# A change to a kernel

A Trainium2 kernel in raw Bass. Each change is traced through the code before it is run; then its result is given, and at the end why.

## The inputs

From the reference program:

~~~python
kernel_name = 'mk_vit_tower_d1_tok_img1024_r4_b50127'
~~~

The reference program's inputs, by name, type and shape:

~~~text
x: float32 [64, 3, 96, 96]
L0_tok_W: float32 [256, 768]
L0_tok_b: float32 [256]
L0_tok_class_token: float32 [1, 1, 256]
L0_tok_pos_embedding: float32 [1, 37, 256]
L0_attn_Wq: float32 [256, 256]
L0_attn_bq: float32 [256]
L0_attn_Wk: float32 [256, 256]
L0_attn_bk: float32 [256]
L0_attn_Wv: float32 [256, 256]
L0_attn_bv: float32 [256]
L0_attn_Wo: float32 [256, 256]
L0_attn_bo: float32 [256]
L0_attn_R: float32 [16, 16]
L0_ffn_rms_w: float32 [256]
L0_ffn_gate_w: float32 [8, 256]
L0_ffn_W1: float32 [8, 256, 1024]
L0_ffn_b1: float32 [8, 1024]
L0_ffn_W2: float32 [8, 1024, 256]
L0_ffn_b2: float32 [8, 256]
~~~

## The kernel

This version passes the check below. Parts that the changes do not touch are left out, as marked.

~~~python
from contextlib import ExitStack
import concourse.bass as bass
from concourse import mybir
F32 = mybir.dt.float32
F32R = mybir.dt.float32r
I32 = mybir.dt.int32
ALU = mybir.AluOpType
ACT = mybir.ActivationFunctionType
AX = mybir.AxisListType
P = 128
IMGS, N = 64, 37
T = IMGS * N
NT = -(-T // P)
D = 256
KD = D // P
PIX = 768
KP = PIX // P
HD = 16
GI = 8
NG = IMGS // GI
GC = GI * N
SL = 64
NE, FF = 8, 1024
KF = FF // P
KS = KF // 2
NS = (T + NE * (P - 1)) // P
LN_EPS, RMS_EPS, Z_EPS = 1e-5, 1e-6, 1e-8
KB = 1024
def pipeline(eng, n, skew, body, first=None, by=2, start=0):
    lo = first or (skew + 1 + by) // by * by
    hi = n // by * by
    for i in range(start, lo):
        body(i, i % by)
    with eng.Fori(lo // by, hi // by) as j:
        for u in range(by):
            body(by * j + u, u)
    for i in range(hi, n + skew):
        body(i, i % by)
def inside(i, n):
    return not isinstance(i, int) or 0 <= i < n
def after(eng, sem, count):
    if not isinstance(count, int) or count > 0:
        eng.wait_ge(sem, count)
def settle(eng, sem, count, settled, value):
    if not isinstance(count, int):
        eng.wait_ge(settled, value)
    eng.wait_ge(sem, count)
def vit_kernel(nc, xin, w_all, Rm, tok_b, cls_tok, pos, small_d, bo, W1, b1, W2, b2, consts, ids, out):
    with ExitStack() as ctx:
        def at(name, shape, dt, offset):
            return nc.alloc_sbuf_tensor_at(name, shape, dt, offset=offset)
        def sem(name):
            return ctx.enter_context(nc.semaphore(name))
        arena_bytes = 212832
        base = -(-nc.sbuf_base // 32) * 32
        ctx.enter_context(nc.sbuf_tensor("arena", [P, arena_bytes // 4], F32))
        class Region:
            def __init__(self, start, end):
                self.at, self.end = start, end
            def put(self, name, shape, dt):
                size = 4
                for s in shape[1:]:
                    size *= s
                size = -(-size // 32) * 32
                t = at(name, shape, dt, base + self.at)
                self.at += size
                assert self.at <= self.end, (name, self.at, self.end)
                return t
        EB = 4 * (KD * FF + KF * D)
        wff = at("wff", [P, NE, KD * FF + KF * D], F32, base)
        WEMB = KP * D
        WQKV = 3 * KD * D
        top0 = NE * EB
        low = Region(0, 2 * EB)
        wemb_hi = low.put("wemb_hi", [P, KP, D], F32R)
        wemb_lo = low.put("wemb_lo", [P, KP, D], F32R)
        x_raw = [low.put(f"x_raw{p}", [P, KP + 1, P], F32) for p in range(2)]
        x_hi = [low.put(f"x_hi{p}", [P, KP + 1, P], F32R) for p in range(2)]
        xhat = [low.put(f"xhat{p}", [P, D], F32) for p in range(2)]
        mid = Region(2 * EB, 5 * EB)
        xn_hi = mid.put("xn_hi", [P, KD, NT * P], F32R)
        xn_lo = mid.put("xn_lo", [P, KD, NT * P], F32R)
        vt1 = mid.put("vt1", [P, KD, GI, SL], F32)
        s_sb = mid.put("s_sb", [P, KD, GC], F32)
        late1 = Region(6 * EB, top0)
        w_raw = late1.put("w_raw", [P, WEMB + WQKV + KD * D], F32)
        x_lo = [late1.put(f"x_lo{p}", [P, KP, P], F32R) for p in range(2)]
        x_raw += [late1.put(f"x_raw{p}", [P, KP + 1, P], F32) for p in range(2, 4)]
        tab_raw = late1.put("tab_raw", [P, D], F32)
        tab_add = late1.put("tab_add", [P, D], F32)
        tab = late1.put("tab", [P, D], F32R)
        tab_tmp = late1.put("tab_tmp", [P, D], F32R)
        late2 = Region(6 * EB, top0)
        outT = late2.put("outT", [P, KD, NT * P], F32)
        kv_sb = late2.put("kv_sb", [P, 2, 2, 4 * P], F32)
        vt = [late2.put("vt0", [P, KD, GI, SL], F32), vt1]
        top = Region(top0, arena_bytes)
        cst = top.put("cst", [P, 5 * P + 2], F32)
        ident, mask = cst[:, 0:P], cst[:, P:2 * P]
        upper, ones = cst[:, 2 * P:3 * P], cst[:, 3 * P:4 * P]
        iota = cst[:, 4 * P:5 * P]
        valid = cst[:, 5 * P:5 * P + 1]
        id1 = top.put("id1", [P, NT], F32)
        small = top.put("small", [P, (3 + 1 + NE) * KD], F32)
        b_c = small[:, 0:3 * KD].rearrange("p (a k) -> p a k", k=KD)
        rms_c = small[:, 3 * KD:4 * KD]
        gate_sb = small[:, 4 * KD:].rearrange("p (k e) -> p k e", k=KD)
        b1_c = top.put("b1_c", [P, NE, KF], F32)
        eps_ln = top.put("eps_ln", [P, 1], F32)
        eps_n = top.put("eps_n", [P, 1], F32)
        eps_z = top.put("eps_z", [P, 1], F32)
        gate_rms = top.put("gate_rms", [P, KD, NE], F32)
        upper_r = top.put("upper_r", [P, P], F32R)
        unit = top.put("unit", [P, NE * NT], F32)
        mr = top.put("mr", [P, NT, 2], F32)
        std = top.put("std", [P, 2], F32)
        rstd = top.put("rstd", [P, 2], F32)
        mvt = [top.put(f"mvt{p}", [P, 2], F32) for p in range(2)]
        bn = [top.put(f"bn{p}", [P, 6], F32) for p in range(2)]
        gidx = top.put("gidx", [P, NS], I32)
        sidx = top.put("sidx", [P, NS], I32)
        slot_score = top.put("slot_score", [P, NS], F32)
        gi = [top.put(f"gi{p}", [P, 1], I32) for p in range(2)]
        si = [top.put(f"si{p}", [P, 1], I32) for p in range(2)]
        spare = top.put("spare", [P, 1], F32)
        e_tile = top.put("e_tile", [P, NS], I32)
        t19_0 = top.put("t19_0", [P, NT], F32)
        t19_1 = top.put("t19_1", [P, NT], F32)
        t19_2 = top.put("t19_2", [P, NT], F32)
        h_start = top.at
        h_tok = top.put("h_tok", [P, NT, D], F32)
        bias_start = top.at
        w1_s = [top.put(f"w1_s{p}", [P, KD, FF], F32) for p in range(2)]
        w2_hi = [top.put(f"w2_hi{p}", [P, KS, D], F32R) for p in range(2)]
        w2_lo = [top.put(f"w2_lo{p}", [P, KS, D], F32R) for p in range(2)]
        b2_bc = top.put("b2_bc", [P, NE, D], F32)
        work_start = top.at
        ph2 = Region(bias_start, work_start)
        wq_hi = ph2.put("wq_hi", [P, 3, KD, D], F32R)
        wq_lo = ph2.put("wq_lo", [P, 3, KD, D], F32R)
        blk = ph2.put("blk", [P, P], F32)
        r_hi = ph2.put("r_hi", [P, P], F32R)
        r_lo = ph2.put("r_lo", [P, P], F32R)
        q_hi = ph2.put("q_hi", [P, KD, GC], F32R)
        q_lo = ph2.put("q_lo", [P, KD, GC], F32R)
        k_hi = ph2.put("k_hi", [P, KD, GC], F32R)
        k_lo = ph2.put("k_lo", [P, KD, GC], F32R)
        kp = [ph2.put(f"kp{p}", [P, KD, GI, SL], F32) for p in range(2)]
        s_q = ph2.put("s_q", [P, KD, GC], F32)
        work = Region(work_start, arena_bytes)
        wo_hi = work.put("wo_hi", [P, KD, D], F32R)
        wo_lo = work.put("wo_lo", [P, KD, D], F32R)
        bo_split = work.put("bo_split", [P, D], F32R)
        ones_r = work.put("ones_r", [P, P], F32R)
        work2 = Region(work.at, arena_bytes)
        rbd_raw = ph2.put("rbd_raw", [P, P], F32)
        bo_raw = work2.put("bo_raw", [P, D], F32)
        bo_tmp = work2.put("bo_tmp", [P, D], F32R)
        kv_t = [work2.put(f"kv_t{r}", [P, 4 * P], F32) for r in range(2)]
        qp = [work2.put("qp0", [P, KD, GC], F32), mid.put("qp1", [P, KD, GC], F32)]
        s_k = ph2.put("s_k", [P, KD, GC], F32)
        work3 = Region(work.at, arena_bytes)
        oh = [(ph2 if p < 2 else work3).put(f"oh{p}", [P, KD, P], F32R) for p in range(4)]
        ol = [(ph2 if p < 2 else work3).put(f"ol{p}", [P, KD, P], F32R) for p in range(4)]
        late3 = Region(6 * EB + 4 * KD * NT * P, top0)
        g_tok = [late3.put(f"g_tok{p}", [P, D], F32) for p in range(2)]
        gT = [late3.put(f"gT{p}", [P, KD, P], F32) for p in range(2)]
        R = NE * NT
        rw = Region(work_start, arena_bytes)
        sp_hot = rw.put("sp_hot", [P, NT, P], F32R)
        rr = Region(h_start, bias_start)
        first_max = rw.put("first_max", [P, NE, NT], F32)
        onehot = rw.put("onehot", [P, NE, NT], F32R)
        rt1 = rw.put("rt1", [P, NE, NT], F32)
        rt2 = rw.put("rt2", [P, NE, NT], F32)
        tot = rw.put("tot", [P, NE, NT], F32)
        mx = rw.put("mx", [P, NT], F32)
        t19 = [t19_0, t19_1, t19_2] + [rw.put(f"t19_{i}", [P, NT], F32) for i in range(3, 6)]
        slot_i = rw.put("slot_i", [P, NT], I32)
        st_i = rw.put("st_i", [P, NT], I32)
        sp_i = rw.put("sp_i", [P, NT], I32)
        t8 = [rw.put(f"t8_{i}", [P, NE], F32) for i in range(6)]
        t8i = rw.put("t8i", [P, NE], I32)
        t26 = [rw.put(f"t26_{i}", [P, NS], F32) for i in range(3)]
        cmp26 = rw.put("cmp26", [P, NS, NE], F32)
        st_hot = rr.put("st_hot", [P, NT, NS], F32)
        sc_hi = rw.put("sc_hi", [P, NT], F32R)
        payload = rr.put("payload", [P, NT, 3, NS], F32R)
        ffn_a, ffn_b = Region(h_start, bias_start), Region(work_start, arena_bytes)
        act_f = [ffn_a.put(f"act_f{p}", [P, KF, P], F32) for p in range(2)]
        act_hi = [ffn_a.put(f"act_hi{p}", [P, KS, P], F32R) for p in range(2)]
        act_lo = [ffn_b.put(f"act_lo{p}", [P, KS, P], F32R) for p in range(2)]
        xT = [ffn_b.put(f"xT{p}", [P, KD, P], F32) for p in range(2)]
        row = [ffn_b.put(f"row{p}", [P, D + 2], F32) for p in range(2)]
        h2c = [ffn_b.put(f"h2c{p}", [P, D], F32) for p in range(2)]
        x_sb = ffn_b.put("x_sb", [P, D], F32)
        o_sb = ffn_b.put("o_sb", [P, D], F32)
        bank = [ctx.enter_context(nc.psum_tensor(f"bank{i}", [P, 2, 512], F32)) for i in range(4)]
        def bk(i):
            return bank[i // 2][:, i % 2, :]
        rows_d = nc.dram_tensor("rows_scratch", [NT * P, D + 2], F32).ap()
        out_rows = out.rearrange("b n d -> (b n) d")
        s = {}
        for name in (
            "w_in0 w_in1 w_rest_in tab_in cst_in zeroed w_emb_hi w_emb_lo w_hi w_split tab_sum tab_hi tab_done blk_done rbd_zero r_in "
            "x_in0 x_in1 x_in2 x_in3 x_hi_ready x_lo_ready emb_half emb_mm h_ready bn_done var_ready std_ready rstd_ready xhat_ready "
            "xhat_T xn_hi_ready xn_lo_ready tail_zero bo_hi bo_ready "
            "v_mm q_mm k_mm v_ready q_hi_ready q_lo_ready sq_ready k_hi_ready k_lo_ready sk_ready fq_mm fk_mm "
            "qp_ready kp_ready pair_T pair_ready kv_mm kv_ready z_ready s_mm o_mm s_copied out_ready "
            "oh_ready ol_ready wo_mm h2_bn h2_mv h2_std h2_rstd h2_kept mr_saved g_ready h2_saved gate_done gT_mm gT_ready logits_mm "
            "rt rt_act rt_pe st_hot_ready hot_ready hot_mm payload_ready payload_pool gather_table tables "
            "wff_in bias_in "
            "gi_ready si_ready row_in0 row_in1 x_ready row_copied x_T xT_ready w1_a w1_b w2_hi_ready w2_lo_ready s1_mm pre_act act_ready act_hi_ready act_lo_ready s2_mm b2_added o_ready "
            "o_saved"
        ).split():
            s[name] = sem(name)
        S = type("S", (), s)
        x_in = [S.x_in0, S.x_in1, S.x_in2, S.x_in3]
        row_in = [S.row_in0, S.row_in1]
        block = ctx.enter_context(nc.Block())
        PIECES = {NT - 3: 2, NT - 2: 0, NT - 1: 1, NT: 3}
        def piece(wq, wo, c):
            return wq[:, c, :, :].rearrange("p k d -> p (k d)") if c < 3 else wo[:].rearrange("p k d -> p (k d)")
        CST = 16 * 6
        WO_BANK = (0, 1, 5, 6)
        W2S = KD * FF + (KF - KS) * D
        HB = KP // 2
        @block.sync
        def _(sp):
            def load_x(i, p):
                after(sp, S.x_lo_ready, 2 * (i - 3))
                sp.dma_start(x_raw[p][:], xin[bass.ds(i, 1)].rearrange("a p k t -> (a p) k t")
                             if not isinstance(i, int) else xin[i]).then_inc(x_in[p], 16)
            wh = HB * D
            sp.dma_start(w_raw[:, 0:wh], w_all[:, 0:wh]).then_inc(S.w_in0, 16)
            load_x(0, 0)
            sp.dma_start(w_raw[:, wh:WEMB], w_all[:, wh:WEMB]).then_inc(S.w_in1, 16)
            for o in (0, 64):
                sp.dma_start(tab_raw[o:o + N, :], pos[0]).then_inc(S.tab_in, 16)
                sp.dma_start(tab_add[o:o + 1, :], cls_tok[0]).then_inc(S.tab_in, 16)
                sp.dma_start(tab_add[o + 1:o + N, :], tok_b[None, :].broadcast_to([N - 1, D])).then_inc(S.tab_in, 16)
            load_x(1, 1)
            load_x(2, 2)
            sp.dma_start(cst[:], consts).then_inc(S.cst_in, 16)
            load_x(3, 3)
            sp.dma_start(small[:], small_d).then_inc(S.cst_in, 16)
            sp.dma_start(id1[:], ids).then_inc(S.cst_in, 16)
            sp.dma_start(b1_c[:], b1).then_inc(S.cst_in, 16)
            for o in (0, 64):
                sp.dma_start(bo_raw[o:o + 1, :], bo[None, :]).then_inc(S.cst_in, 16)
            sp.dma_start(w_raw[:, WEMB:], w_all[:, WEMB:]).then_inc(S.w_rest_in, 16)
            sp.wait_ge(S.rbd_zero, 1)
            for h in range(P // HD):
                sp.dma_start(rbd_raw[h * HD:(h + 1) * HD, h * HD:(h + 1) * HD], Rm).then_inc(S.r_in, 16)
            with sp.Fori(1, NT // 4) as j:
                for p in range(4):
                    load_x(4 * j + p, p)
            for i in range(NT // 4 * 4, NT):
                load_x(i, i % 4)
            def load_expert(e, done):
                sp.dma_start(wff[:, e, 0:KD * FF].rearrange("p (k f) -> p k f", k=KD),
                             W1[e].rearrange("(k p) f -> p k f", p=P)).then_inc(done, 16)
                sp.dma_start(wff[:, e, KD * FF:].rearrange("p (k d) -> p k d", k=KF),
                             W2[e].rearrange("(k p) d -> p k d", p=P)).then_inc(done, 16)
            sp.wait_ge(S.xn_lo_ready, NT)
            load_expert(0, S.wff_in)
            load_expert(1, S.wff_in)
            load_expert(5, S.wff_in)
            sp.wait_ge(S.out_ready, NG)
            for e in range(2, 5):
                load_expert(e, S.wff_in)
            for c in range(5):
                i, n = 4 * c, min(4, NT - 4 * c)
                sp.wait_ge(S.h2_kept, i + n)
                sp.dma_start(rows_d[i * P:(i + n) * P, 0:D].rearrange("(i p) d -> p i d", p=P),
                             h_tok[:, i:i + n, :]).then_inc(S.h2_saved, 16)
            sp.wait_ge(S.g_ready, NT)
            sp.dma_start(rows_d[:, D:].rearrange("(i p) d -> p i d", p=P), mr[:]).then_inc(S.mr_saved, 16)
            sp.dma_start(b2_bc[:], b2[None].broadcast_to([P, NE, D])).then_inc(S.bias_in, 16)
            sp.wait_ge(S.logits_mm, NT)
            for e in range(6, NE):
                load_expert(e, S.wff_in)
        @block.gpsimd
        def _(pool):
            nc.gpsimd.memset(rbd_raw[:], 0.0).then_inc(S.rbd_zero, 1)
            for p in range(2):
                nc.gpsimd.memset(kp[p][:, :, :, N:], 0.0).then_inc(S.zeroed, 1)
            nc.gpsimd.memset(vt[1][:, :, :, N:], 0.0).then_inc(S.zeroed, 1)
            nc.gpsimd.memset(eps_ln[:], LN_EPS).then_inc(S.zeroed, 1)
            nc.gpsimd.memset(eps_n[:], RMS_EPS * LN_EPS)
            nc.gpsimd.memset(spare[:], 0.0)
            nc.gpsimd.memset(unit[:], 1.0)
            nc.gpsimd.memset(eps_z[:], Z_EPS).then_inc(S.zeroed, 1)
            def body(i, p):
                for h in range(2):
                    settle(pool, S.x_hi_ready, 2 * i + h + 1, S.cst_in, CST)
                    after(pool, S.emb_mm if h else S.emb_half, i - 1)
                    ks = slice(h * HB, h * HB + HB)
                    nc.gpsimd.tensor_tensor(x_lo[p % 2][:, ks, :], x_raw[p][:, ks, :], x_hi[p % 2][:, ks, :].bitcast(F32),
                                            ALU.subtract).then_inc(S.x_lo_ready, 1)
            pipeline(pool, NT, 0, body, by=4)
            pool.wait_ge(S.xn_lo_ready, NT)
            nc.gpsimd.memset(vt[0][:, :, :, N:], 0.0).then_inc(S.tail_zero, 1)
            nc.gpsimd.memset(outT[:, :, T:], 0.0).then_inc(S.tail_zero, 1)
            def low_out(i, p):
                settle(pool, S.oh_ready, i + 1, S.cst_in, CST)
                after(pool, S.wo_mm, i - 3)
                nc.gpsimd.tensor_tensor(ol[p][:], outT[:, :, bass.ds(i * P, P)], oh[p][:].bitcast(F32),
                                        ALU.subtract).then_inc(S.ol_ready, 1)
            pipeline(pool, NT, 0, low_out, by=4)
            pool.wait_ge(S.st_hot_ready, 1)
            for c, val in ((0, id1[:]), (2, t19_2[:])):
                nc.gpsimd.tensor_tensor(payload[:, :, c, :], st_hot[:], val[:, :, None].broadcast_to([P, NT, NS]),
                                        ALU.mult).then_inc(S.payload_pool, 1)
            pool.wait_ge(S.h2_saved, 16 * 5)
            pool.wait_ge(S.mr_saved, 16)
            def gather(t, p):
                pool.wait_ge(S.gather_table, 1)
                after(pool, S.x_ready, t - 1)
                after(pool, S.row_copied, t - 1)
                after(pool, row_in[p], 16 * (t // 2))
                nc.gpsimd.tensor_copy(gi[p][:], gidx[:, bass.ds(t, 1)]).then_inc(S.gi_ready, 1)
                pool.wait_ge(S.gi_ready, t + 1)
                nc.gpsimd.tensor_tensor(spare[:], spare[:], spare[:], ALU.add)
                nc.gpsimd.indirect_dma_start(
                    row[p][:], None, rows_d, bass.IndirectOffsetOnAxis(ap=gi[p][:, 0:1], axis=0)
                ).then_inc(row_in[p], 16)
            def scatter(t, p):
                if isinstance(t, int):
                    pool.wait_ge(S.tables, 1)
                settle(pool, S.o_ready, t + 1, S.tables, 1)
                after(pool, S.o_saved, 16 * t)
                nc.gpsimd.tensor_copy(si[p][:], sidx[:, bass.ds(t, 1)]).then_inc(S.si_ready, 1)
                pool.wait_ge(S.si_ready, t + 1)
                nc.gpsimd.tensor_tensor(spare[:], spare[:], spare[:], ALU.add)
                nc.gpsimd.indirect_dma_start(
                    out_rows, bass.IndirectOffsetOnAxis(ap=si[p][:, 0:1], axis=0), o_sb[:], None,
                    bounds_check=T - 1, oob_is_err=False).then_inc(S.o_saved, 16)
            def body4(t, p):
                if inside(t, NS):
                    gather(t, p)
                if inside(t - 2, NS):
                    settle(pool, S.act_hi_ready, t - 2 + 1, S.gather_table, 1)
                    after(pool, S.s2_mm, t - 2 - 1)
                    nc.gpsimd.tensor_tensor(act_lo[p][:], act_f[p][:, KF - KS:, :], act_hi[p][:].bitcast(F32),
                                            ALU.subtract).then_inc(S.act_lo_ready, 1)
                if inside(t - 3, NS):
                    scatter(t - 3, 1 - p)
            pipeline(pool, NS, 3, body4)
            pool.wait_ge(S.o_saved, 16 * NS)
        @block.scalar
        def _(act):
            def w_half(h):
                act.wait_ge(S.w_in1 if h else S.w_in0, 16)
                nc.scalar.copy(wemb_hi[:, h * HB:(h + 1) * HB, :].rearrange("p k d -> p (k d)"),
                               w_raw[:, h * HB * D:(h + 1) * HB * D]).then_inc(S.w_emb_hi, 1)
            w_half(0)
            def body(i, p):
                if inside(i, NT):
                    act.wait_ge(x_in[p], 16 * (i // 4 + 1))
                    for h in range(2):
                        after(act, S.emb_mm if h else S.emb_half, i - 1)
                        ks = slice(HB, KP + 1) if h else slice(0, HB)
                        nc.scalar.copy(x_hi[p % 2][:, ks, :], x_raw[p][:, ks, :]).then_inc(S.x_hi_ready, 1)
                    if isinstance(i, int) and i == 0:
                        w_half(1)
                    if isinstance(i, int) and i == 1:
                        act.wait_ge(S.zeroed, 5)
                j = i - 2
                if inside(j, NT):
                    act.wait_ge(S.var_ready, j + 1)
                    nc.scalar.activation(std[:, p % 2:p % 2 + 1], mvt[p % 2][:, 1:2], ACT.Sqrt,
                                         bias=eps_ln[:, 0:1]).then_inc(S.std_ready, 1)
                j = i - 3
                if inside(j, NT):
                    act.wait_ge(S.xhat_T, j + 1)
                    nc.scalar.copy(xn_hi[:, :, bass.ds(j * P, P)],
                                   bk(3 - p % 2)[:, 0:D].rearrange("p (k t) -> p k t", k=KD)).then_inc(S.xn_hi_ready, 1)
                if isinstance(i, int) and i in PIECES:
                    act.wait_ge(S.w_rest_in, 16)
                    c = PIECES[i]
                    nc.scalar.copy(piece(wq_hi, wo_hi, c), w_raw[:, WEMB + c * KD * D:WEMB + (c + 1) * KD * D]).then_inc(S.w_hi, 1)
                    if c == 3:
                        act.wait_ge(S.r_in, 16 * (P // HD))
                        nc.scalar.mul(r_hi[:], rbd_raw[:], 0.25).then_inc(S.w_hi, 1)
            pipeline(act, NT, 3, body, 4, 4)
            def proj(g, mm, pair, hi, hi_ready, sq, sq_ready, bias_row, free):
                act.wait_ge(mm, g + 1)
                after(act, free, g)
                for m in range(KD):
                    ins = nc.scalar.activation(hi[:, m, :], bank[pair][:, m, 0:GC], ACT.Identity,
                                               bias=b_c[:, bias_row, m:m + 1])
                ins.then_inc(hi_ready, 1)
                for m in range(KD):
                    ins = nc.scalar.activation(sq[:, m, :], bank[pair][:, m, 0:GC], ACT.Square,
                                               bias=b_c[:, bias_row, m:m + 1])
                ins.then_inc(sq_ready, 1)
            def pairs(g, js):
                for j in js:
                    act.wait_ge(S.pair_T, 4 * g + j + 1)
                    after(act, S.kv_mm, 4 * g + j - 1)
                    nc.scalar.copy(kv_t[j % 2][:], bk(6 + j % 2)).then_inc(S.pair_ready, 1)
            def residual(i, p):
                q = p % 2
# ... lines 405 to 452 left out
            act.wait_ge(S.rt, 3)
            nc.scalar.activation(rt2[:], rt1[:], ACT.Exp).then_inc(S.rt_act, 1)
            def body4(i, p):
                q = 1 - p
# ... lines 457 to 467 left out
                def silu(t):
                    if inside(t, NS):
                        act.wait_ge(S.pre_act, t + 1)
                        nc.scalar.activation(act_f[p][:], act_f[p][:], ACT.Silu).then_inc(S.act_ready, 1)
                        act.wait_ge(S.act_ready, t + 1)
                        after(act, S.s2_mm, t - 1)
                        nc.scalar.copy(act_hi[p][:], act_f[p][:, KF - KS:, :]).then_inc(S.act_hi_ready, 1)
                def rows(t):
                    if inside(t, NS):
                        act.wait_ge(S.x_T, t + 1)
                        after(act, S.s1_mm, t - 1)
                        for k in range(KD):
                            ins = nc.scalar.mul(xT[q][:, k, :], bk(6)[:, k * P:(k + 1) * P], rms_c[:, k:k + 1])
                        ins.then_inc(S.xT_ready, 1)
# ... lines 482 to 487 left out
        def _(dve):
            V = nc.vector
# ... lines 490 to 547 left out
            dve.wait_ge(S.bo_hi, 1)
            V.tensor_copy(bo_split[0:1, :], bo_raw[0:1, :])
            V.tensor_copy(bo_tmp[64:65, :], bo_raw[64:65, :]).then_inc(S.bo_hi, 1)
            dve.wait_ge(S.bo_hi, 2)
            V.tensor_tensor(bo_split[64:65, :], bo_raw[64:65, :], bo_tmp[64:65, :].bitcast(F32),
                            ALU.subtract).then_inc(S.bo_ready, 1)
            def low_part(g, pair, bias_row, hi, hi_ready, other, lo, lo_ready, free):
                dve.wait_ge(hi_ready, g + 1)
                dve.wait_ge(other, g + 1)
                after(dve, free, g)
                for m in range(KD):
                    ins = V.scalar_tensor_tensor(lo[:, m, :], bank[pair][:, m, 0:GC], b_c[:, bias_row, m:m + 1],
                                                 hi[:, m, :].bitcast(F32), ALU.add, ALU.subtract)
                ins.then_inc(lo_ready, 1)
            def mask_kv(g, p, half_i):
                dve.wait_ge(S.kv_mm, 4 * g + 2 * half_i + 2)
                after(dve, S.o_mm, g)
                for u in range(2):
                    ins = V.tensor_tensor(kv_sb[:, half_i, u, :].rearrange("p (a c) -> p a c", a=4),
                                          bk(4 + u).rearrange("p (a c) -> p a c", a=4),
                                          mask[:, None, :].broadcast_to([P, 4, P]), ALU.mult)
                ins.then_inc(S.kv_ready, 1)
# ... lines 570 to 616 left out
            def it(x):
                return x[:, None, :].broadcast_to([P, NE, NT])
            def ex(x):
                return x[:, :, None].broadcast_to([P, NE, NT])
# ... lines 621 to 623 left out
            def r(name, ins):
                done[name] = len(done) + 1
                ins.then_inc(S.rt, 1)
            def need(name):
                dve.wait_ge(S.rt, done[name])
# ... lines 629 to 632 left out
            need("max")
            r("is_max", V.tensor_tensor(first_max[:], logit_ei, it(mx), ALU.is_equal))
            r("below", V.tensor_tensor(rt1[:], logit_ei, it(mx), ALU.subtract))
            prio = iota[:, NE:0:-1]
            need("is_max")
            r("prio", V.tensor_tensor(first_max[:], first_max[:], ex(prio), ALU.mult))
            need("prio")
            r("first", V.tensor_reduce(t19[0][:], first_max[:].rearrange(tiles_last), AX.X, ALU.max))
            need("first")
            r("onehot", V.tensor_tensor(onehot[:], it(t19[0]), ex(prio), ALU.is_equal))
            need("onehot")
            r("valid", V.tensor_scalar(onehot[:, :, NT - 1], onehot[:, :, NT - 1].bitcast(F32), valid, None, ALU.mult))
            dve.wait_ge(S.rt_act, 1)
            r("sum", V.tensor_reduce(t19[1][:], rt2[:].rearrange(tiles_last), AX.X, ALU.add))
            dve.wait_ge(S.rt_pe, 1)
            r("tot", V.tensor_copy(tot[:].rearrange("p e i -> p (e i)"), bk(6)[:, 0:R]))
            need("sum")
            r("score", V.reciprocal(t19[1][:], t19[1][:]))
            need("tot")
            r("scan", V.tensor_tensor_scan(rt1[:].rearrange(flat), unit[:], tot[:].rearrange(flat), 0.0,
                                           ALU.mult, ALU.add))
            need("score")
            r("score_valid", V.tensor_scalar(t19[1][:, NT - 1:NT], t19[1][:, NT - 1:NT], valid, None, ALU.mult))
            need("scan")
            r("before", V.tensor_tensor(tot[:], rt1[:], tot[:], ALU.subtract))
            need("score_valid")
            r("score_hi", V.tensor_copy(sc_hi[:], t19[1][:]))
            need("before")
            r("tokens", V.tensor_tensor(t8[0][:], rt1[:, :, NT - 1], tot[:, :, 0], ALU.subtract))
            need("tokens")
            r("rank", V.tensor_tensor(rt1[:].rearrange(flat), bk(5)[:, 0:R], tot[:].rearrange(flat), ALU.add))
            r("round", V.tensor_scalar(t8i[:], t8[0][:], float(P - 1), None, ALU.add))
            r("score_lo", V.tensor_tensor(t19_2[:], t19[1][:], sc_hi[:].bitcast(F32), ALU.subtract))
            need("round")
            r("shift", V.tensor_scalar(t8i[:], t8i[:], 7, None, ALU.arith_shift_right))
            need("shift")
            r("tiles", V.tensor_copy(t8[1][:], t8i[:]))
            need("tiles")
            r("ends", V.tensor_tensor_scan(t8[2][:], unit[:, 0:NE], t8[1][:], 0.0, ALU.mult, ALU.add))
            need("ends")
            r("starts", V.tensor_tensor(t8[3][:], t8[2][:], t8[1][:], ALU.subtract))
            need("starts")
            r("offset", V.scalar_tensor_tensor(t8[4][:], t8[3][:], float(P), tot[:, :, 0], ALU.mult, ALU.subtract))
            need("offset")
            r("slots", V.tensor_tensor(rt1[:], rt1[:], ex(t8[4]), ALU.add))
            need("slots")
            r("own", V.tensor_tensor(rt1[:], rt1[:], onehot[:].bitcast(F32), ALU.mult))
            need("own")
            r("slot", V.tensor_reduce(t19[3][:], rt1[:].rearrange(tiles_last), AX.X, ALU.add))
            need("slot")
            r("slot_i", V.tensor_copy(slot_i[:], t19[3][:]))
# ... lines 684 to 695 left out
            for a, b in ((0, NT // 2), (NT // 2, NT)):
                V.tensor_tensor(sp_hot[:, a:b, :], iota[:, None, :].broadcast_to([P, b - a, P]),
                                t19[5][:, a:b, None].broadcast_to([P, b - a, P]), ALU.is_equal).then_inc(S.hot_ready, 1)
                if a == 0:
                    dve.wait_ge(S.st_hot_ready, 1)
                    V.tensor_tensor(payload[:, :, 1, :], st_hot[:], sc_hi[:].bitcast(F32)[:, :, None].broadcast_to([P, NT, NS]),
                                    ALU.mult).then_inc(S.payload_ready, 1)
            r("passed", V.tensor_tensor(cmp26[:], iota[:, 0:NS, None].broadcast_to([P, NS, NE]),
                                        t8[2][:, None, :].broadcast_to([P, NS, NE]), ALU.is_ge))
            need("passed")
            r("e", V.tensor_reduce(t26[0][:], cmp26[:], AX.X, ALU.add))
            need("e")
            r("e_tile", V.tensor_scalar(e_tile[:], t26[0][:], float(NE - 1), None, ALU.min))
            dve.wait_ge(S.hot_mm, NT)
            V.tensor_scalar(gidx[:], bk(7)[:, 0:NS], -1.0, 0.0, ALU.add, ALU.max).then_inc(S.gather_table, 1)
            r("empty", V.tensor_scalar(t26[1][:], bk(7)[:, 0:NS], 0.0, 4096.0, ALU.is_equal, ALU.mult))
            r("score_part", V.tensor_copy(t26[2][:], bk(7)[:, NS:2 * NS]))
            need("empty")
            r("sidx", V.scalar_tensor_tensor(sidx[:], bk(7)[:, 0:NS], -1.0, t26[1][:], ALU.add, ALU.add))
            need("score_part")
            V.tensor_tensor(slot_score[:], bk(7)[:, 2 * NS:3 * NS], t26[2][:], ALU.add).then_inc(S.tables, 1)
            def body4(i, p):
                q = 1 - p
# ... lines 719 to 724 left out
                if inside(t, NS):
# ... lines 726 to 728 left out
                    V.tensor_tensor(act_f[p][:], bank[p][:].rearrange("p a (b t) -> p (a b) t", t=P),
                                    b1_c[:, bass.ds(e, 1), :].rearrange("p a k -> p (a k)")[:, :, None].broadcast_to([P, KF, P]),
                                    ALU.add).then_inc(S.pre_act, 1)
                    dve.wait_ge(S.w2_hi_ready, t + 1)
# ... lines 733 to 739 left out
                if inside(t, NS):
                    dve.wait_ge(S.s2_mm, t + 1)
                    dve.wait_ge(S.b2_added, t + 1)
                    after(dve, S.o_saved, 16 * t)
                    V.scalar_tensor_tensor(o_sb[:], bk(7)[:, 0:D], slot_score[:, bass.ds(t, 1)], h2c[q][:],
                                           ALU.mult, ALU.add).then_inc(S.o_ready, 1)
                t = i - 1
# ... lines 747 to 750 left out
                if inside(i, NS):
                    dve.wait_ge(row_in[p], 16 * (i // 2 + 1))
                    after(dve, S.x_T, i)
                    V.tensor_scalar(x_sb[:], row[p][:, 0:D], row[p][:, D:D + 1], row[p][:, D + 1:D + 2],
                                    ALU.subtract, ALU.mult).then_inc(S.x_ready, 1)
            dve.wait_ge(S.tables, 1)
# ... lines 757 to 760 left out
        def _(pe):
            def mm(o, lhsT, rhs, first, last):
                return nc.tensor.matmul(o, lhsT, rhs, start=first, stop=last, skip_group_check=True)
            def mm3(o, w, x, first, last):
                mm(o, w[1], x[0], first, False)
                mm(o, w[0], x[1], False, False)
                return mm(o, w[0], x[0], False, last)
            def project(g, which, pair):
                for m in range(KD):
                    for k in range(KD):
                        ins = mm3(bank[pair][:, m, 0:GC],
                                  (wq_hi[:, which, k, m * P:(m + 1) * P], wq_lo[:, which, k, m * P:(m + 1) * P]),
                                  (xn_hi[:, k, bass.ds(g * GC, GC)], xn_lo[:, k, bass.ds(g * GC, GC)]),
                                  k == 0, k == KD - 1)
                return ins
# ... lines 776 to 809 left out
            def feature(pair, hi, lo, sq, between=None):
                for m in range(KD):
                    o = bank[pair][:, m, 0:GC]
                    for n, (w, x) in enumerate(((r_lo, hi), (r_hi, lo), (r_hi, hi), (blk, sq))):
                        ins = mm(o, w[:], x[:, m, :], n == 0, n == 3)
                        if between:
                            between(4 * m + n)
                return ins
            def output(h, ph, n):
                b, m = n // KD, n % KD
                if n == 0:
                    pe.wait_ge(S.kv_ready, 2 * h + 1)
                    pe.wait_ge(S.pair_ready, 4 * h + 4)
                if n == GI:
                    pe.wait_ge(S.kv_ready, 2 * h + 2)
                c = (b // 2 % 2) * 2 * P + m * P
                return mm(bk(6 + m)[:, b * N:(b + 1) * N], kv_sb[:, b // 4, b % 2, c:c + P],
                          qp[ph][:, m, b * N:(b + 1) * N], True, True)
            def pair_T(g, p, j):
                pe.wait_ge(S.kp_ready, g + 1)
                pe.wait_ge(S.v_ready, g + 1)
                after(pe, S.pair_ready, 4 * g + j - 1)
                if j < 2:
                    after(pe, S.out_ready, g)
                o = bk(6 + j % 2)
                for c, buf in enumerate((vt[p], kp[p])):
                    for m in range(KD):
                        ins = nc.tensor.transpose(o[:, (2 * c + m) * P:(2 * c + m + 1) * P], buf[:, m, 2 * j:2 * j + 2, :].rearrange("p b t -> p (b t)"),
                                                  ident)
                ins.then_inc(S.pair_T, 1)
            def pair_kv(g, j):
                pe.wait_ge(S.pair_ready, 4 * g + j + 1)
                if j == 2:
                    pe.wait_ge(S.kv_ready, 2 * g + 1)
                for u in range(2):
                    for m in range(KD):
                        ins = mm(bk(4 + u)[:, ((j % 2) * 2 + m) * P:((j % 2) * 2 + m + 1) * P],
                                 kv_t[j % 2][64 * u:64 * u + N, (2 + m) * P:(3 + m) * P],
                                 kv_t[j % 2][64 * u:64 * u + N, m * P:(m + 1) * P], True, True)
                ins.then_inc(S.kv_mm, 1)
            def residual(i, p):
# ... lines 851 to 874 left out
            def attend(i, p):
# ... lines 876 to 899 left out
                if inside(h, NG):
                    if inside(g, NG):
                        pe.wait_ge(S.v_ready, g + 1)
                    else:
                        pe.wait_ge(S.s_copied, h + 1)
                    pair_kv(h, 0)
# ... lines 906 to 911 left out
                if inside(h, NG):
                    pair_kv(h, 2)
                    pair_kv(h, 3)
                first_half = (lambda n: output(h, ph, n)) if inside(h, NG) else None
                if inside(g, NG):
                    pe.wait_ge(S.k_lo_ready, g + 1)
                    feature(1, k_hi, k_lo, s_k, first_half).then_inc(S.fk_mm, 1)
                else:
                    residual(1, 1)
                    for n in range(GI):
# ... lines 922 to 937 left out
            for i in range(NT):
                if i in (0, NT // 2):
                    pe.wait_ge(S.hot_ready, 1 if i == 0 else 2)
                mm(bk(7)[:, 0:3 * NS], sp_hot[:, i, :], payload[:, i, :, :].rearrange("p c s -> p (c s)"),
                   i == 0, i == NT - 1).then_inc(S.hot_mm, 1)
            def x_T(t, p):
                pe.wait_ge(S.x_ready, t + 1)
                after(pe, S.xT_ready, t)
                for k in range(KD):
                    ins = nc.tensor.transpose(bk(6)[:, k * P:(k + 1) * P], x_sb[:, k * P:(k + 1) * P], ident)
                ins.then_inc(S.x_T, 1)
            def body4(i, p):
# ... lines 950 to 953 left out
                if inside(t, NS):
# ... lines 955 to 957 left out
                    after(pe, S.pre_act, t - 1)
                    for f in range(KF):
                        for k in range(KD):
                            ins = mm(bank[p][:, f // 4, f % 4 * P:(f % 4 + 1) * P], w1_s[p][:, k, f * P:(f + 1) * P],
# ... lines 962 to 966 left out
                if inside(t, NS):
                    e = pe.value_load(e_tile[0:1, bass.ds(t, 1)], min_val=0, max_val=NE - 1)
                    after(pe, S.o_ready, t)
                    pe.wait_ge(S.act_ready, t + 1)
                    for k in range(KF - KS):
                        c = KD * FF + k * D
                        mm(bk(7)[:, 0:D], act_f[q][:, k, :], wff[:, bass.ds(e, 1), c:c + D].rearrange("p a n -> p (a n)"),
                           k == 0, False)
                    pe.wait_ge(S.w2_lo_ready, t + 1)
                    pe.wait_ge(S.act_lo_ready, t + 1)
                    for k in range(KS):
                        ins = mm3(bk(7)[:, 0:D], (act_hi[q][:, k, :], act_lo[q][:, k, :]),
                                  (w2_hi[q][:, k, :], w2_lo[q][:, k, :]), False, k == KS - 1)
                    ins.then_inc(S.s2_mm, 1)
            pe.wait_ge(S.tables, 1)
            pipeline(pe, NS, 3, body4)
def kernel(**inputs):
# ... lines 984 to 987 left out
    def blocks(w):
        k, m = w.shape
        return np.ascontiguousarray(w.reshape(k // P, P, m).transpose(1, 0, 2).reshape(P, -1))
# ... lines 991 to 1005 left out
    consts = np.concatenate([
        np.eye(P, dtype=f), (head[:, None] == head[None, :]).astype(f),
        (np.arange(P)[:, None] < np.arange(P)[None, :]).astype(f), np.ones((P, P), f),
        np.tile(np.arange(P, dtype=f), (P, 1)),
        np.tile((np.arange(P) < T - (NT - 1) * P).astype(f)[:, None], (1, 2))], axis=1)
# ... lines 1011 to 1015 left out
    arrays = {
        "xin": xin, "w_all": w_all, "Rm": inputs["L0_attn_R"], "tok_b": inputs["L0_tok_b"],
        "cls_tok": inputs["L0_tok_class_token"], "pos": inputs["L0_tok_pos_embedding"],
        "small": small, "bo": inputs["L0_attn_bo"],
        "W1": inputs["L0_ffn_W1"], "b1": np.asarray(inputs["L0_ffn_b1"]).reshape(NE, KF, P).transpose(2, 0, 1), "W2": inputs["L0_ffn_W2"], "b2": inputs["L0_ffn_b2"],
        "consts": consts, "ids": ids,
    }
    arrays = {k: np.ascontiguousarray(v) for k, v in arrays.items()}
    nc = bacc.Bacc("TRN2", target_bir_lowering=False, num_devices=1)
    args = [nc.dram_tensor(k, v.shape, mybir.dt.from_np(v.dtype), kind="ExternalInput").ap() for k, v in arrays.items()]
    out = nc.dram_tensor("out", (IMGS, N, D), F32, kind="ExternalOutput").ap()
# ... lines 1027 to 1030 left out
~~~

## The check

Each version is built for the chip and then run in the instruction-level simulator with its race detector on. The run must end, and the outputs must be finite and agree with the reference within bounds. A version can fail by a data race, a semaphore race, a deadlock, NaN or inf, wrong values, a read of memory that it has not written, or a refusal by the build. The simulator fills memory that was never written with NaN and refuses most reads of bytes that still belong to an earlier tile.

## Change 1, to the kernel above

~~~diff
--- before.py
+++ after.py
@@ -22,7 +22,7 @@
 SL = 64
 NE, FF = 8, 1024
 KF = FF // P
-KS = KF // 2
+KS = 5
 NS = (T + NE * (P - 1)) // P
 LN_EPS, RMS_EPS, Z_EPS = 1e-5, 1e-6, 1e-8
 KB = 1024
@@ -154,9 +154,9 @@
         ones_r = work.put("ones_r", [P, P], F32R)
         work2 = Region(work.at, arena_bytes)
         rbd_raw = ph2.put("rbd_raw", [P, P], F32)
-        bo_raw = work2.put("bo_raw", [P, D], F32)
-        bo_tmp = work2.put("bo_tmp", [P, D], F32R)
-        kv_t = [work2.put(f"kv_t{r}", [P, 4 * P], F32) for r in range(2)]
+        bo_raw = ph2.put("bo_raw", [P, D], F32)
+        bo_tmp = ph2.put("bo_tmp", [P, D], F32R)
+        kv_t = [(work2 if r else ph2).put(f"kv_t{r}", [P, 4 * P], F32) for r in range(2)]
         qp = [work2.put("qp0", [P, KD, GC], F32), mid.put("qp1", [P, KD, GC], F32)]
         s_k = ph2.put("s_k", [P, KD, GC], F32)
         work3 = Region(work.at, arena_bytes)
@@ -169,20 +169,21 @@
         rw = Region(work_start, arena_bytes)
         sp_hot = rw.put("sp_hot", [P, NT, P], F32R)
         rr = Region(h_start, bias_start)
-        first_max = rw.put("first_max", [P, NE, NT], F32)
+        rq = Region(bias_start, work_start)
+        first_max = rq.put("first_max", [P, NE, NT], F32)
         onehot = rw.put("onehot", [P, NE, NT], F32R)
-        rt1 = rw.put("rt1", [P, NE, NT], F32)
-        rt2 = rw.put("rt2", [P, NE, NT], F32)
-        tot = rw.put("tot", [P, NE, NT], F32)
+        rt1 = rq.put("rt1", [P, NE, NT], F32)
+        rt2 = rq.put("rt2", [P, NE, NT], F32)
+        tot = rq.put("tot", [P, NE, NT], F32)
         mx = rw.put("mx", [P, NT], F32)
         t19 = [t19_0, t19_1, t19_2] + [rw.put(f"t19_{i}", [P, NT], F32) for i in range(3, 6)]
         slot_i = rw.put("slot_i", [P, NT], I32)
         st_i = rw.put("st_i", [P, NT], I32)
         sp_i = rw.put("sp_i", [P, NT], I32)
-        t8 = [rw.put(f"t8_{i}", [P, NE], F32) for i in range(6)]
-        t8i = rw.put("t8i", [P, NE], I32)
-        t26 = [rw.put(f"t26_{i}", [P, NS], F32) for i in range(3)]
-        cmp26 = rw.put("cmp26", [P, NS, NE], F32)
+        t8 = [rq.put(f"t8_{i}", [P, NE], F32) for i in range(6)]
+        t8i = rq.put("t8i", [P, NE], I32)
+        t26 = [rq.put(f"t26_{i}", [P, NS], F32) for i in range(3)]
+        cmp26 = rq.put("cmp26", [P, NS, NE], F32)
         st_hot = rr.put("st_hot", [P, NT, NS], F32)
         sc_hi = rw.put("sc_hi", [P, NT], F32R)
         payload = rr.put("payload", [P, NT, 3, NS], F32R)
@@ -193,8 +194,8 @@
         xT = [ffn_b.put(f"xT{p}", [P, KD, P], F32) for p in range(2)]
         row = [ffn_b.put(f"row{p}", [P, D + 2], F32) for p in range(2)]
         h2c = [ffn_b.put(f"h2c{p}", [P, D], F32) for p in range(2)]
-        x_sb = ffn_b.put("x_sb", [P, D], F32)
-        o_sb = ffn_b.put("o_sb", [P, D], F32)
+        x_sb = ffn_a.put("x_sb", [P, D], F32)
+        o_sb = ffn_a.put("o_sb", [P, D], F32)
         bank = [ctx.enter_context(nc.psum_tensor(f"bank{i}", [P, 2, 512], F32)) for i in range(4)]
         def bk(i):
             return bank[i // 2][:, i % 2, :]
~~~

### Trace

1. Hunks in order.
 - `KS` goes from 4 to 5. This touches the shapes of `w2_hi`, `w2_lo`, `act_hi`, `act_lo`, the split points `W2S` and `KF - KS`, the PE loops over k, and the address `work_start`.
 - `bo_raw`, `bo_tmp` and `kv_t0` move from `work2` to `ph2`; `kv_t1` stays in `work2`.
 - A region `rq` over `bias_start..work_start` takes `first_max`, `rt1`, `rt2`, `tot`, `t8`, `t8i`, `t26`, `cmp26` out of `rw`.
 - `x_sb` and `o_sb` move from `ffn_b` to `ffn_a`.
 - No semaphore, wait or PSUM bank is edited.

2. `KS` arithmetic. PE runs `for k in range(KF - KS)`, now k = 0..2, with `act_f[q][:, k, :]` against `wff` columns `KD * FF + k * D`. It then runs `for k in range(KS)`, five `mm3` calls over `act_hi`, `act_lo`, `w2_hi`, `w2_lo`. `act_hi` is copied from `act_f[p][:, KF - KS:, :]`, slabs 3..7, which has five slabs, and `act_lo` subtracts the same slice. `W2S = KD * FF + (KF - KS) * D` starts at slab 3. Together 3 + 5 = 8 = `KF`. The first matmul has `k == 0` as start and the last has `k == KS - 1` as stop. No printed line assumes equal halves. The copies into `w2_hi` are in left-out lines of `body4`.

3. Addresses. `top0` = 8 × 16384 = 131072. The fixed part of `top` before `h_tok` adds 5632, so `h_start` = 136704. `h_tok` is 19456, giving `bias_start` = 156160. Then `w1_s` 16384, `w2_hi` 10240, `w2_lo` 10240, `b2_bc` 8192 give `work_start` = 201216. `ph2` therefore has 45056 bytes, and everything built from `work_start` has 212832 − 201216 = 11616.

4. `ph2` sum: `wq` pair 12288, `blk` and `r` pair 1536, q and k pairs 9472, `kp` 8192, `s_q` 2368, `rbd_raw` 512 reach 34368. Then `bo_raw` 1024, `bo_tmp` 1024, `kv_t0` 2048, `s_k` 2368 reach 40832. `oh0`, `oh1`, `ol0`, `ol1` add 4096 and reach 44928, 128 below the limit. It fits.

5. Work sums. `wo` pair, `bo_split`, `ones_r` take 5632. `work2`: `kv_t1` to 7680, `qp0` to 10048. `work3`: four tiles of 1024 to 9728. `rw`: `sp_hot` 9728, `onehot` 608, `mx` 96, three `t19` 288, three integer rows 288, `sc_hi` 96 give 11104. `ffn_b`: `act_lo` 5120, `xT` 2048, `row` 2112, `h2c` 2048 give 11328. `ffn_a`: `act_f` 8192, `act_hi` 5120, `x_sb` and `o_sb` 2048 give 15360 of 19456. `rq` uses 2432 + 192 + 32 + 384 + 832 = 3872. All asserts hold, and all offsets are multiples of 32.

6. Do the moved early buffers meet another tenant? `bo_raw`, `bo_tmp` and `kv_t0` now sit at `ph2` 34368..38464. Within `ph2` nothing shares those bytes. The later tenants are `w2_lo` (26624..36864) and `b2_bc` (36864..45056). The `b2_bc` DMA follows `sp.wait_ge(S.g_ready, NT)`, the end of the residual phase, when the last `kv_t0` and `oh1` reads lie behind. `w2_lo` belongs to the expert loop, later still. The visible order closes this.

7. `work3` over `work2` has changed. `oh2` and `oh3` now lie on `kv_t1`, and `ol2`, `ol3` on the first 2048 bytes of `qp0`. Before, `ol2` and `ol3` lay on `kv_t0`, while `oh2` and `oh3` lay on the two dead `bo` buffers. Can `oh2` be written while PE still reads `kv_t1` in `pair_kv(7, 3)`? In the last round PE issues `pair_kv(h, 2)`, `pair_kv(h, 3)` and then `residual(1, 1)`, so tiles 0 and 1 overlap attention, and those use `ph2` slots. The writer of `oh2` is in the left-out `residual`. The printed passing layout already needed `ol2` to come after `kv_mm` = 31, because it overwrote `kv_t0`; pool's only wait that can bring this is `oh_ready`. That points to an `oh2` issued after a wait late in attention, though the exact value is not printed.

8. `qp0` serves even groups, `qp1` (in `mid`) odd ones. Group 7 uses `qp1`, so the last reader of `qp0` is group 6's `output`, one round earlier than the last `kv_t1` read. `ol2` is written after `oh_ready` reaches 3, later than `oh2`. This is weaker than the demand of step 7, so it adds nothing.

9. `x_sb` at `ffn_a` 13312..14336 and `o_sb` after it cover `h_tok` tiles 13 and 14. The readers include the row-saving DMAs. Pool does `pool.wait_ge(S.h2_saved, 16 * 5)`, the full count of five DMAs, and `mr_saved`, before any gather. DVE writes `x_sb` after `dve.wait_ge(row_in[p], ...)`. The Trainium skill says on its DMA page that the full count of 16 per DMA means the data has landed, and 80 is all five. `st_hot` and `payload` end at 7936, below `x_sb`. The enlarged `act_hi` (8192..13312) is written later than `x_ready`. Closed.

10. `ffn_b` on the new `rw`: `row` (7168..9280) lies on `sp_hot`. The gather waits `gather_table`, which DVE raises after `dve.wait_ge(S.hot_mm, NT)`, so PE has read `sp_hot`. `h2c` (9280..11328) lies on the tail of `sp_hot`, `onehot`, `mx`, `t19_3` onward and `sc_hi`. Their printed last readers are routing ops before `hot_mm`, and `h2c` takes data of gathered rows. Closed.

11. `rq` lies on `wq_hi` and then on `w1_s0`. Writes by `V.tensor_tensor(first_max...)` come after the logits, long after `project` for group 7 read `wq_hi`. At the other end, `t26` occupies 2656..3040 of `w1_s0`, and `t26[1]` and `t26[2]` are read by "sidx" and by the `slot_score` op that raises `S.tables`. Can an expert copy into `w1_s0` begin before `tables`? Picking an expert needs `e_tile`, which is complete earlier than `tables`, so an engine waiting only for `rt` or `gather_table` would collide.

12. Testing step 11: `dve.wait_ge(S.tables, 1)` stands before the DVE loop, and `pe.wait_ge(S.tables, 1)` before the PE loop. Pool writes no `w1_s`. ACT's wait and the copies are in left-out lines. The printed engines all start their expert loops at `tables`, and an `e_tile` count on `rt` would be a hard-coded number far up the chain. No printed line shows an early copy.

13. Weighing. Sizes, split points, `x_sb`, `o_sb` and the `ffn_b` overlays are covered by printed lines. The riskiest new accesses are `w1_s0` over `t26`, which the `S.tables` waits close for DVE and PE, and `oh2` over `kv_t1`, whose ordering line is left out. A data race is the alternative if ACT starts early in either place. No printed line establishes one, so the forecast is a pass.

Verdict before the run: it passes the check (chance of passing: 70 in 100).

### Result

The version passed the check.

## Why change 1 passed

A near version failed with a data race:

~~~text
RaceCondition: Single-core race (core 0)
WRITE(first_max_148) without proper synchronization with prior op READ(h_tok_103) that updates h2_saved to 16, but this WRITE only waited on h2_saved >= 0. The prior op is SDMA packets on HWDGE queue of SP (qSPDynamicHW) engines 0,1,2,3,4,5,6,7,8,9,10,11,12,13,14,15 (#54 on engine 0).
Prior Instruction I-293 :  SP DMACopy wait:S[h2_kept]>=4 out=[dt.float32@rows_scratch_set:[[258, 128], [33024, 4], [1, 256]]] in=[dt.float32@h_tok_103_set:[[4864, 128], [256, 4], [1, 256]]] queue=qSPDynamicHW mode=Copy oob_is_err=True cce_op=AluOpType.bypass single_packet=False ant_dge_precooked=True  update:S[h2_saved]+=16
[cut]
~~~

From that version to this one:

~~~diff
--- before.py
+++ after.py
@@ -170,9 +170,10 @@
         sp_hot = rw.put("sp_hot", [P, NT, P], F32R)
         rr = Region(h_start, bias_start)
-        first_max = rr.put("first_max", [P, NE, NT], F32)
+        rq = Region(bias_start, work_start)
+        first_max = rq.put("first_max", [P, NE, NT], F32)
         onehot = rw.put("onehot", [P, NE, NT], F32R)
-        rt1 = rr.put("rt1", [P, NE, NT], F32)
-        rt2 = rr.put("rt2", [P, NE, NT], F32)
-        tot = rr.put("tot", [P, NE, NT], F32)
+        rt1 = rq.put("rt1", [P, NE, NT], F32)
+        rt2 = rq.put("rt2", [P, NE, NT], F32)
+        tot = rq.put("tot", [P, NE, NT], F32)
         mx = rw.put("mx", [P, NT], F32)
         t19 = [t19_0, t19_1, t19_2] + [rw.put(f"t19_{i}", [P, NT], F32) for i in range(3, 6)]
@@ -180,8 +181,8 @@
         st_i = rw.put("st_i", [P, NT], I32)
         sp_i = rw.put("sp_i", [P, NT], I32)
-        t8 = [rr.put(f"t8_{i}", [P, NE], F32) for i in range(6)]
-        t8i = rr.put("t8i", [P, NE], I32)
-        t26 = [rr.put(f"t26_{i}", [P, NS], F32) for i in range(3)]
-        cmp26 = rr.put("cmp26", [P, NS, NE], F32)
+        t8 = [rq.put(f"t8_{i}", [P, NE], F32) for i in range(6)]
+        t8i = rq.put("t8i", [P, NE], I32)
+        t26 = [rq.put(f"t26_{i}", [P, NS], F32) for i in range(3)]
+        cmp26 = rq.put("cmp26", [P, NS, NE], F32)
         st_hot = rr.put("st_hot", [P, NT, NS], F32)
         sc_hi = rw.put("sc_hi", [P, NT], F32R)
~~~

The easiest place to break was the new home of `first_max`, `rt1`, `rt2`, `tot` and the smaller routing buffers. `rq = Region(bias_start, work_start)` puts their 3872 bytes inside the 6144 bytes of `wq_hi`, which PE reads in `project` before the logits exist. `w1_s0` takes those bytes later, and DVE and PE enter the expert loop only after `wait_ge(S.tables, 1)`.

The near version used `rr = Region(h_start, bias_start)`, which is `h_tok`. Its message names the pair: I-293, an SP DMA, reads four tiles of `h_tok_103` and raises `h2_saved`, while the write of `first_max_148` "only waited on h2_saved >= 0". The printed "is_max" sequence has no `h2_saved` wait, and `need("max")` covers only DVE's own chain. Moving the names to `rq` takes them off the bytes that DMA reads, so no such wait is needed.

The rule, from the message, is that an engine's write over a DMA's source must be ordered after that DMA's completion; the skill's DMA page says only the full 16 means all data has landed.

`x_sb` and `o_sb` do lie on `h_tok`. They are covered by `pool.wait_ge(S.h2_saved, 16 * 5)`, which precedes the gathers that feed them.

On a chip. No chip run of this version is shown, and a pass in the simulator leaves that open.

The trace in hindsight. The forecast was right. Step 11 decided it: the routing buffers land on `wq_hi`, dead by then. It did not ask why they avoid `h_tok`, the point the near version's race shows; step 9 met that hazard for `x_sb`.

Step 12 is false: "The printed engines all start their expert loops at `tables`". Pool's first gathers wait for `S.gather_table`; only `scatter` waits for `S.tables`. Pool writes no `w1_s`, so the finding survives.

Steps 7 and 12 rested on left-out lines. The pass settles both doubts for the simulator: `oh2` over `kv_t1`, and an early copy into `w1_s0`. The recounted totals 201216, 44928, 11104, 11328, 15360 and 3872 hold.

To carry over. When scratch buffers move onto bytes of an earlier tenant, list that tenant's last readers and writers, DMAs that save it to DRAM included, and find the wait, or chain of waits, that orders the first new write after their completion (for earlier compute of the same engine an explicit drain serves too); if there is none, add one or move the buffers onto bytes whose tenant is already dead.
